# A change to a kernel

A Trainium2 kernel in raw Bass. Each change is traced through the code before it is run; then its result is given, and at the end why.

## The inputs

From the reference program:

~~~python
kernel_name = 'mk_cond_seq_d4_seqx_r8_014b35'
~~~

The reference program's inputs, by name, type and shape:

~~~text
x: float32 [128, 32, 256]
itok_B_1_2: int32 [128]
itok_B_17_1546: int32 [128]
_lenS: int32 [128]
L0_cond_W_down: float32 [3, 256, 128]
L0_cond_b_down: float32 [3, 128]
L0_cond_W_up: float32 [3, 128, 256]
L0_cond_b_up: float32 [3, 256]
L0_cond_gamma: float32 [3, 256]
L0_cond_beta: float32 [3, 256]
L1_cond_Wq: float32 [256, 256]
L1_cond_Wk: float32 [256, 256]
L1_cond_Wv: float32 [256, 256]
L1_cond_Wp: float32 [256, 256]
L1_cond_bp: float32 [256]
L1_cond_cW1: float32 [256, 1024]
L1_cond_cb1: float32 [1024]
L1_cond_cW2: float32 [1024, 256]
L1_cond_cb2: float32 [256]
L1_cond_mW1: float32 [512, 1024]
L1_cond_mb1: float32 [1024]
L1_cond_mW2: float32 [1024, 256]
L1_cond_mb2: float32 [256]
L2_cond_Wq: float32 [256, 256]
L2_cond_Wk: float32 [256, 256]
L2_cond_Wv: float32 [256, 256]
L2_cond_Wp: float32 [256, 256]
L2_cond_bp: float32 [256]
L2_cond_cW1: float32 [256, 1024]
L2_cond_cb1: float32 [1024]
L2_cond_cW2: float32 [1024, 256]
L2_cond_cb2: float32 [256]
L2_cond_mW1: float32 [512, 1024]
L2_cond_mb1: float32 [1024]
L2_cond_mW2: float32 [1024, 256]
L2_cond_mb2: float32 [256]
L3_cond_W_down: float32 [3, 256, 128]
L3_cond_b_down: float32 [3, 128]
L3_cond_W_up: float32 [3, 128, 256]
L3_cond_b_up: float32 [3, 256]
L3_cond_ln_w: float32 [3, 256]
L3_cond_ln_b: float32 [3, 256]
~~~

## The kernel

This version passes the check below. Parts that the changes do not touch are left out, as marked.

~~~python
from contextlib import ExitStack
import concourse.bass as bass
from concourse import mybir
F32 = mybir.dt.float32
F32R = mybir.dt.float32r
I32 = mybir.dt.int32
ALU = mybir.AluOpType
ACT = mybir.ActivationFunctionType
AXX = mybir.AxisListType.X
P = 128
HI, LO = 0, 1
SIDE = (5, 6, 7)
NEG = -3.0e38
EPS = 1e-5
def build(nc, x, role_ids, codes, l0, l1, l2, l3, out):
    NB, S, H = x.shape
    R, _, K = l0["W_down"].shape
    HID = l1["cW1"].shape[1]
    KT = H // P
    MT = HID // P
    T = 512
    G = T // P
    CB = T // S
    NC = NB * S // T
    QB = P // S
    TILES = 2 * MT
    SCALE = float(H) ** -0.5
# ... lines 28 to 32 left out
    with ctx:
        def sb(name, shape, dt=F32):
            return ctx.enter_context(nc.sbuf_tensor(name, shape, dt))
        def sem(name):
            return ctx.enter_context(nc.semaphore(name))
        w_m = sb("w_m", [P, 2, KT, H], F32R)
        w_vp = sb("w_vp", [P, 2, KT, H], F32R)
        w_c1 = sb("w_c1", [P, 2, KT, HID], F32R)
        w_c2 = sb("w_c2", [P, 2, MT, H], F32R)
        w_m1 = sb("w_m1", [P, 2, 2 * KT, HID], F32R)
        w_m2 = sb("w_m2", [P, 2, MT, H], F32R)
        e_down = sb("e_down", [P, 2, KT, R, K], F32R)
        e_up = sb("e_up", [P, 2, R, H], F32R)
        stage = sb("stage", [P, 4, 512])
        ident = sb("ident", [P, P])
        ident_r = sb("ident_r", [P, P], F32R)
        block_mask = sb("block_mask", [P, P])
        mask_f = sb("mask_f", [P, R, NB])
        mask_r = sb("mask_r", [64, NB])
        mask_t = sb("mask_t", [P, R, NB // QB])
        one_hot = sb("one_hot", [P, KT, NB])
        g0_sel = sb("g0_sel", [P, KT, NB])
        b0_sel = sb("b0_sel", [P, KT, NB])
        bias = sb("bias", [P, 64])
        up_bias = [sb(f"up_bias{i}", [64, H], F32R) for i in range(2)]
        gb3 = sb("gb3", [64, 2 * H], F32R)
        index = sb("index", [P, 4])
        neg_half = sb("neg_half", [P, G])
        y = sb("y", [P, G, H])
        x_new = sb("x_new", [P, KT, T])
        x_mlp = sb("x_mlp", [P, KT, T])
        x_out = sb("x_out", [P, KT, T])
        x_t = sb("x_t", [P, 2, KT, T], F32R)
        a_t = sb("a_t", [P, 2, KT, T], F32R)
        v_t = sb("v_t", [P, 2, G, H], F32R)
        att = sb("att", [P, 2, KT, T], F32R)
        cms = sb("cms", [P, 2, KT, T], F32R)
        res = sb("res", [P, KT, T])
        gel = sb("gel", [P, 2, T])
# ... lines 72 to 82 left out
        rstd = sb("rstd", [P, G])
        p_t = a_t[:, :, 0, :]
        sel2 = soft
        bank = [ctx.enter_context(nc.psum_tensor(f"bank{i}", [P, 512], F32)) for i in range(8)]
        hid_bank, y_bank = bank[0:3], bank[3:5]
# ... lines 88 to 94 stand in the diff
        prep_pe, prep_act, prep_dve = sem("prep_pe"), sem("prep_act"), sem("prep_dve")
        hid_mm, gelu_done, hid_hi, hid_lo, hid_used = (sem(n) for n in (
            "hid_mm", "gelu_done", "hid_hi", "hid_lo", "hid_used"))
        cms_f, cms_hi, cms_lo, res_done = (sem(n) for n in ("cms_f", "cms_hi", "cms_lo", "res_done"))
        out_sum, out_clip, moved = sem("out_sum"), sem("out_clip"), sem("moved")
        xa_hi, xa_lo, a_mm, a_hi, a_lo = (sem(n) for n in ("xa_hi", "xa_lo", "a_mm", "a_hi", "a_lo"))
        v_mm, v_hi, v_lo, score_mm, soft_dve, exp_done = (sem(n) for n in (
            "v_mm", "v_hi", "v_lo", "score_mm", "soft_dve", "exp_done"))
        p_mm, p_hi, p_lo, att_mm, att_hi, att_lo = (sem(n) for n in (
            "p_mm", "p_hi", "p_lo", "att_mm", "att_hi", "att_lo"))
        xin_mm, xh_hi, xh_lo, down_mm, sel_dve, sel_gelu, h_hi, h_lo = (sem(n) for n in (
            "xin_mm", "xh_hi", "xh_lo", "down_mm", "sel_dve", "sel_gelu", "h_hi", "h_lo"))
        masks_done, up_mm, y_acc, ln_stats, ln_aggr, ln_var, ln_rstd, y_norm = (sem(n) for n in (
            "masks_done", "up_mm", "y_acc", "ln_stats", "ln_aggr", "ln_var", "ln_rstd", "y_norm"))
        xt_mm, x_gamma, x_beta, gb_mm, gb_mul, gb_add = (sem(n) for n in (
            "xt_mm", "x_gamma", "x_beta", "gb_mm", "gb_mul", "gb_add"))
        CB1, MB1, BP, CB2, MB2, BD = 0, MT, 2 * MT, 2 * MT + 2, 2 * MT + 4, 2 * MT + 6
        def bias_col(block, col):
            return bias[:, 32 * block + col:32 * block + col + 1]
        def pieces(expert, layer):
# ... lines 115 to 119 left out
            def wide(w, target):
                rows = w.rearrange("(t p) n -> t p n", p=P)
                return [(rows[t][:, n:n + 512].unsqueeze(1), lambda s, t=t, n=n: target[:, s, t:t + 1, n:n + 512])
                        for t in range(rows.shape[0]) for n in range(0, HID, 512)]
            def narrow(w, target):
                rows = w.rearrange("(t p) n -> p t n", p=P)
                return [(rows[:, t:t + 2, :], lambda s, t=t: target[:, s, t:t + 2, :]) for t in range(0, MT, 2)]
            return (found + wide(layer["cW1"], w_c1) + narrow(layer["cW2"], w_c2)
                    + wide(layer["mW1"], w_m1) + narrow(layer["mW2"], w_m2))
        PIECES = pieces(l0, l1) + pieces(l3, l2)
        NP = len(PIECES) // 2
# ... lines 131 to 140 stand in the diff
        def tok(ap):
            return ap.rearrange("p (b s) -> p b s", s=S)
        def f(ap):
            return ap.bitcast(F32)
        def side(j, first):
            if first:
                t = j + 1 if not isinstance(j, int) or j + 1 < NC else None
                h = j + 2 if not isinstance(j, int) or j + 2 < NC else None
                return j + 1, t, h
            a = j + 1 if not isinstance(j, int) or j + 1 < 2 * NC else None
            t = j - 2 if not isinstance(j, int) or j - 2 >= NC else None
            h = j - 1 if not isinstance(j, int) or NC <= j - 1 < 2 * NC else None
            return a, t, h
        def run_slots(eng, slot):
            slot(-1, True)
            slot(0, True)
            with eng.Fori(1, NC - 2) as j:
# ... lines 158 to 162 left out
            with eng.Fori(NC + 2, 2 * NC - 1) as j:
                slot(j, False)
            for j in range(2 * NC - 1, 2 * NC + 2):
                slot(j, False)
        def has_mlp(j):
            return not isinstance(j, int) or 0 <= j < 2 * NC
        def not_first(j):
            return not isinstance(j, int) or j > 0
# ... lines 171 to 185 stand in the diff
                c = bass.ds(h, 1)
                sp.dma_start(y[:].unsqueeze(1), x_rows[:, c, :, :]).then_inc(x_in, 16)
            def load_mid(a):
                if isinstance(a, int):
                    sp.wait_ge(mid_stored, 16 * (NC if a > NC + 1 else NC - 1))
                sp.wait_ge(moved, a)
                sp.dma_start(x_new[:].unsqueeze(1), scratch.rearrange("c p (t n) -> p c t n", n=T)[:, bass.ds(a - NC, 1), :, :]
                             ).then_inc(mid_in, 16)
            def store_mid(j):
                sp.wait_ge(out_clip, KT * (j + 1))
                sp.dma_start(scratch.rearrange("c p (t n) -> p c t n", n=T)[:, bass.ds(j, 1), :, :],
                             x_out[:].unsqueeze(1)).then_inc(mid_stored, 16)
# ... lines 198 to 229 stand in the diff
                load_piece(i)
            def slot(j, first):
                a, t, h = side(j, first)
                if not first and t is not None:
                    store_out(t)
# ... lines 235 to 248 stand in the diff
                    for i in range(NP + P_C1, NP + P_M1):
                        load_piece(i)
                    store_mid(NC - 1)
# ... lines 252 to 257 stand in the diff
                    load_mid(NC)
                if not first and (not isinstance(j, int) or j + 2 < 2 * NC):
                    load_mid(j + 2)
            slot(0, True)
            with sp.Fori(1, NC - 2) as j:
# ... lines 263 to 267 left out
            with sp.Fori(NC + 2, 2 * NC - 2) as j:
# ... lines 269 to 271 left out
            sp.wait_ge(mid_stored, 16 * NC)
            sp.wait_ge(out_stored, 16 * NC)
        @block.gpsimd
        def _(pool):
# ... lines 276 to 280 left out
            link(pool.memset(ident[:], 0.0))
            link(pool.affine_select(out=ident[:], in_=ident[:], compare_op=ALU.not_equal, fill=1.0, base=0,
# ... lines 283 to 293 left out
            pool.tensor_copy(ident_r[:], ident[:]).then_inc(pool_const, 1)
            def spread_masks(h, c, before):
                if not isinstance(h, int) or h > 0:
                    pool.wait_ge(up_mm, 8 * h)
# ... lines 298 to 304 left out
            def add_beta(t):
                for m in range(KT):
                    pool.wait_ge(x_gamma, KT * t + m + 1)
                    pool.tensor_tensor(tok(x_new[:, m, :]), tok(x_new[:, m, :]), chunk_bc(b0_sel[:, m, :], t),
                                       ALU.add).then_inc(x_beta, 1)
            def residual(j):
                pool.wait_ge(moved, j + 1)
                pool.wait_ge(cms_hi, KT * (j + 1))
                for m in range(KT):
                    pool.wait_ge(cms_lo, KT * j + m + 1)
# ... lines 315 to 321 stand in the diff
            pool.wait_ge(table_step, TABLES)
            pool.wait_ge(pe_const, 2)
            spread_masks(0, 0, None)
            power(0)
            def slot(j, first):
# ... lines 327 to 333 stand in the diff
                    residual(j)
                if h is not None:
                    c = h if first else h - NC
                    spread_masks(h, c, t if not first else None)
                    power(h)
                if isinstance(j, int) and j == NC - 1:
                    pool.wait_ge(hid_used, TILES * j + MT)
                    for i in range(NP + P_EXP, NP + P_C2):
                        split_piece(i)
                    pool.wait_ge(hid_mm, TILES * (j + 1))
                    for i in range(NP + P_C2, NP + P_M1):
                        split_piece(i)
                    pool.wait_ge(hid_used, TILES * (j + 1))
                    for i in range(NP + P_M1, NP + P_M2):
                        split_piece(i)
            run_slots(pool, slot)
# ... lines 350 to 356 stand in the diff
                act.activation((w_m, w_vp)[n][:, HI].rearrange("p t n -> p (t n)"), src[:],
                               ACT.Identity).then_inc(prep_act, 1)
            def hi_head_x(h, first, a):
                if first:
                    for m in range(KT):
# ... lines 362 to 364 left out
                        act.activation(x_t[:, HI, m, :], (S1, S2)[m][:], ACT.Identity).then_inc(xh_hi, 1)
# ... lines 366 to 368 left out
                act.wait_ge(up_mm, 8 * h)
                for m in range(KT):
                    act.activation(x_t[:, HI, m, :], x_out[:, m, :], ACT.Identity).then_inc(xh_hi, 1)
            def head_gelu(h):
# ... lines 373 to 375 left out
                if not isinstance(h, int) or h > 0:
                    act.wait_ge(up_mm, 8 * h)
                act.activation(h_t[:, HI, :], sel[:], ACT.Identity).then_inc(h_hi, 1)
            def hi_att_x(a, first, h_before):
                if first:
                    act.wait_ge(x_beta, KT * (a + 1))
                else:
                    act.wait_ge(mid_in, 16 * (a - NC + 1))
                if not isinstance(a, int) or a > 0:
                    act.wait_ge(v_mm, 2 * a)
                if h_before is not None:
                    act.wait_ge(up_mm, 8 * h_before + 2)
                for m in range(KT):
                    act.activation(x_t[:, HI, m, :], x_new[:, m, :], ACT.Identity).then_inc(xa_hi, 1)
            def hi_a(a):
                for m in range(KT):
                    act.wait_ge(a_mm, KT * a + m + 1)
                    act.activation(a_t[:, HI, m, :], (S2, S0)[m][:], ACT.Identity).then_inc(a_hi, 1)
# ... lines 394 to 396 left out
            def hi_v(a, n):
                act.wait_ge(v_mm, 2 * a + n + 1)
                act.activation(v_t[:, HI, 2 * n:2 * n + 2, :].rearrange("p g n -> p (g n)"), (S2, S0)[n][:],
                               ACT.Identity).then_inc(v_hi, 1)
# ... lines 401 to 403 left out
            def hi_att(a, blk):
                for m in range(KT):
                    act.wait_ge(att_mm, KT * a + m + 1)
                    act.activation(att[:, HI, m, :], (S0, S1)[m][:], ACT.Identity,
                                   bias=bias_col(blk, BP + m)).then_inc(att_hi, 1)
            def gelu(j, n, blk):
# ... lines 410 to 412 left out
                col = CB1 + n if n < MT else MB1 + n - MT
                act.activation(gel[:, n % 2, :], hid_bank[n % 3][:], ACT.Gelu,
                               bias=bias_col(blk, col)).then_inc(gelu_done, 1)
            def hi_cms(j):
                for m in range(KT):
                    act.wait_ge(cms_f, KT * j + m + 1)
                    act.activation(cms[:, HI, m, :], res[:, m, :], ACT.Identity).then_inc(cms_hi, 1)
            def move(a):
                if not isinstance(a, int) or a > 0:
                    act.wait_ge(res_done, KT * a)
                act.wait_ge(xa_lo, KT * (a + 1))
                act.activation(x_mlp[:], x_new[:], ACT.Copy).then_inc(moved, 1)
            def slot(j, first):
                a, t, h = side(j, first)
                blk = 0 if first else 1
                ablk = 0 if first and not (isinstance(j, int) and j == NC - 1) else 1
                startup = isinstance(j, int) and j == -1
                turn = isinstance(j, int) and j == NC - 1
# ... lines 431 to 457 stand in the diff
                        hi_p(a)
                        move(a)
                    if startup and n in (3, 5, 9, 12):
                        for i in {3: range(12, 14), 5: range(14, 16), 9: range(16, 20), 12: range(20, 24)}[n]:
# ... lines 462 to 467 stand in the diff
            hi_prep(0, 0, hid_bank[2])
            head_gelu(0)
            hi_prep(0, 1, hid_bank[1])
            for i in range(8, 12):
                hi_piece(i)
            run_slots(act, slot)
        @block.vector
        def _(dve):
            ids = x_mlp[:, 1, :].bitcast(I32)
            work = res
            dve.memset(gel[:, 0, 0:P], 0.0).then_inc(dve_const, 1)
            for r in (*up_bias, gb3):
                last = dve.memset(f(r[:]), 0.0)
            last.then_inc(dve_const, 1)
# ... lines 482 to 486 left out
            dve.wait_ge(ids_in, 32)
            dve.wait_ge(pool_const, 9 + QB)
            roles, code, tmp = work[:, 0, 0:NB], work[:, 0, NB:2 * NB], work[:, 0, 2 * NB:3 * NB]
            link(dve.tensor_copy(roles, ids[:, 0:NB]))
            link(dve.tensor_copy(code, ids[:, NB:2 * NB]))
            link(dve.tensor_scalar(tmp, roles, 0.0, float(R), ALU.is_lt, ALU.mult))
            link(dve.tensor_tensor(roles, roles, tmp, ALU.add))
            link(dve.tensor_scalar(roles, roles, 0.0, float(R - 1), ALU.max, ALU.min))
            for r in range(R):
# ... lines 496 to 499 left out
            for q in range(QB):
                for r in range(R):
                    link(dve.tensor_copy(mask_t[S * q:S * q + S, r, :],
                                         mask_f[S * q:S * q + S, r, :].rearrange("p (g q) -> p q g", q=QB)[:, q, :]))
            def lo_piece(i):
                dve.wait_ge(w_hi, i + 1)
                dve.tensor_tensor(PIECES[i][1](LO), stage_view(i), f(PIECES[i][1](HI)), ALU.subtract).then_inc(w_lo, 1)
            def prep_copy(k, n, src):
                dve.wait_ge(prep_pe, 4 * k + (1, 1, 3)[n])
                dve.tensor_copy(res[:, (0, 1, 0)[n], :], src[:]).then_inc(prep_dve, 1)
            def prep_lo(k, n, src):
                dve.wait_ge(prep_act, 2 * k + n + 1)
                w = (w_m, w_vp)[n]
                dve.tensor_tensor(w[:, LO].rearrange("p t n -> p (t n)"), src[:],
                                  f(w[:, HI].rearrange("p t n -> p (t n)")), ALU.subtract).then_inc(prep_dve, 1)
            def lo_head_x(h, first):
                for m in range(KT):
                    dve.wait_ge(xh_hi, KT * h + m + 1)
                    src = (S1, S2)[m][:] if first else x_out[:, m, :]
                    dve.tensor_tensor(x_t[:, LO, m, :], src, f(x_t[:, HI, m, :]), ALU.subtract).then_inc(xh_lo, 1)
            def select(h, first, a):
# ... lines 521 to 524 left out
                if not isinstance(h, int) or h > 0:
                    dve.wait_ge(h_lo, h)
                for r in range(R):
                    dve.wait_ge(down_mm, R * h + r + 1)
# ... lines 529 to 531 left out
                    dve.scalar_tensor_tensor(out=tok(to[:]), in0=tok((S1, S2, S0)[r][:]), scalar=bias_col(blk, BD + r),
# ... lines 533 to 540 left out
            UP_BANKS = (S1, S2, S0, S1, S2, S0, S1, S2)
            def accumulate(h, first, steps):
                for u in steps:
                    pair = u % 2
                    dve.wait_ge(up_mm, 8 * h + u + 1)
                    src = UP_BANKS[u]
                    yp = y[:, 2 * pair:2 * pair + 2, :].rearrange("p g n -> p (g n)")
                    if u < 2:
                        if first:
                            dve.wait_ge(x_in, 16 * (h + 1))
                            dve.tensor_tensor(yp, src[:], yp, ALU.add).then_inc(y_acc, 1)
                        else:
                            if not isinstance(h, int) or h > NC:
                                dve.wait_ge(out_stored, 16 * (h - NC))
                            dve.tensor_copy(yp, src[:]).then_inc(y_acc, 1)
                        continue
                    dve.wait_ge(y_acc, 8 * h + u - 1)
                    for i in range(2):
# ... lines 559 to 561 left out
                        last = dve.scalar_tensor_tensor(out=y[:, g, :], in0=src[:, i * H:(i + 1) * H], scalar=m,
# ... lines 563 to 586 left out
            def tail_out(t, gs):
                for g in gs:
                    dve.wait_ge(gb_mm, G * (t - NC) + g + 1)
                    src = (S1, S2, S0, S1)[g]
                    dve.tensor_tensor(y[:, g, :], y[:, g, :], src[:, 0:H], ALU.mult).then_inc(gb_mul, 1)
                    dve.wait_ge(gb_mul, G * (t - NC) + g + 1)
                    dve.tensor_tensor(y[:, g, :], y[:, g, :], src[:, H:2 * H], ALU.add).then_inc(gb_add, 1)
# ... lines 594 to 598 left out
            def lo_a(a):
                for m in range(KT):
                    dve.wait_ge(a_hi, KT * a + m + 1)
                    dve.tensor_tensor(a_t[:, LO, m, :], (S2, S0)[m][:], f(a_t[:, HI, m, :]), ALU.subtract
                                      ).then_inc(a_lo, 1)
            def tiles(ap):
                return ap.rearrange("p (g n) -> p g n", n=P)
            def soft_max(a):
                dve.wait_ge(score_mm, a + 1)
                if not isinstance(a, int) or a > 0:
                    dve.wait_ge(p_mm, a)
                dve.scalar_tensor_tensor(out=tiles(soft[:]), in0=tiles(S1[:]), scalar=SCALE,
# ... lines 611 to 625 left out
            def lo_v(a, n):
                dve.wait_ge(v_hi, 2 * a + n + 1)
                v = v_t[:, :, 2 * n:2 * n + 2, :].rearrange("p s g n -> p s (g n)")
                dve.tensor_tensor(v[:, LO], (S2, S0)[n][:], f(v[:, HI]), ALU.subtract).then_inc(v_lo, 1)
# ... lines 630 to 632 left out
            def lo_att(a, blk):
                for m in range(KT):
                    dve.wait_ge(att_hi, KT * a + m + 1)
                    dve.scalar_tensor_tensor(out=att[:, LO, m, :], in0=(S0, S1)[m][:], scalar=bias_col(blk, BP + m),
                                             in1=f(att[:, HI, m, :]), op0=ALU.add, op1=ALU.subtract
                                             ).then_inc(att_lo, 1)
            def split_hidden(j, n):
# ... lines 640 to 644 left out
                dve.tensor_copy(hid[:, HI, n % 3, :], gel[:, n % 2, :]).then_inc(hid_hi, 1)
                dve.wait_ge(hid_hi, TILES * j + n + 1)
                dve.tensor_tensor(hid[:, LO, n % 3, :], gel[:, n % 2, :], f(hid[:, HI, n % 3, :]), ALU.subtract
                                  ).then_inc(hid_lo, 1)
            def cms_sum(j, first, blk):
# ... lines 650 to 653 left out
                if isinstance(j, int) and j == NC - 1:
                    dve.wait_ge(prep_pe, 8)
                for m in range(KT):
                    dve.scalar_tensor_tensor(out=tok(res[:, m, :]), in0=tok(y_bank[m][:]), scalar=bias_col(blk, CB2 + m),
                                             in1=chunk_bc(one_hot[:, m, :], c), op0=ALU.add, op1=ALU.add
                                             ).then_inc(cms_f, 1)
            def cms_split(j):
                for m in range(KT):
                    dve.wait_ge(cms_hi, KT * j + m + 1)
                    dve.tensor_tensor(cms[:, LO, m, :], res[:, m, :], f(cms[:, HI, m, :]), ALU.subtract
                                      ).then_inc(cms_lo, 1)
            def finish(j, first, blk):
                dve.wait_ge(hid_used, TILES * (j + 1))
                dve.wait_ge(res_done, KT * (j + 1))
                if first or (isinstance(j, int) and j == NC):
                    if not_first(j):
                        dve.wait_ge(mid_stored, 16 * j)
                else:
                    dve.wait_ge(xh_lo, KT * j)
                for m in range(KT):
                    dve.scalar_tensor_tensor(out=x_out[:, m, :], in0=y_bank[m][:], scalar=bias_col(blk, MB2 + m),
                                             in1=res[:, m, :], op0=ALU.add, op1=ALU.add).then_inc(out_sum, 1)
                for m in range(KT):
                    dve.wait_ge(out_sum, KT * j + m + 1)
                    dve.tensor_scalar(x_out[:, m, :], x_out[:, m, :], 0.0, 1.0, ALU.max, ALU.min
                                      ).then_inc(out_clip, 1)
            def slot(j, first):
                a, t, h = side(j, first)
                blk = 0 if first else 1
                startup = isinstance(j, int) and j == -1
                turn = isinstance(j, int) and j == NC - 1
                ablk = 0 if first and not turn else 1
                mlp = has_mlp(j)
                for n in range(TILES):
# ... lines 688 to 722 stand in the diff
                    if n == 9 and a is not None:
                        lo_p(a)
                    if h is not None:
                        if n == 10:
                            select(h, first, a)
# ... lines 728 to 732 left out
                    if startup and n in (3, 5, 9, 12):
                        for i in {3: range(12, 14), 5: range(14, 16), 9: range(16, 20), 12: range(20, 24)}[n]:
                            lo_piece(i)
# ... lines 736 to 738 left out
                    moments(h)
                if mlp:
                    finish(j, first, blk)
                if h is not None:
                    normalize(h)
            dve.wait_ge(pe_const, 1)
            link(dve.tensor_copy(bias[:], y_bank[0][:, 0:64]))
            lo_head_x(0, True)
            for i in range(4):
                lo_piece(i)
            dve.wait_ge(pe_const, 2)
            link(dve.tensor_copy(g0_sel[:].rearrange("p m b -> p (m b)"), y_bank[1][:, 0:KT * NB]))
            link(dve.tensor_copy(b0_sel[:].rearrange("p m b -> p (m b)"), y_bank[1][:, KT * NB:2 * KT * NB]))
            for to, raw in ((up_bias[0], x_new[:, 1, 0:H]), (up_bias[1], x_new[:, 1, H:2 * H]), (gb3, x_new[:, 0, :])):
                link(dve.tensor_copy(to[0:R, :], raw[0:R, :]))
                link(dve.tensor_copy(to[32:32 + R, :], raw[32:32 + R, :]))
                link(dve.tensor_tensor(to[32:32 + R, :], raw[32:32 + R, :], f(to[32:32 + R, :]), ALU.subtract))
            for i in range(4, 8):
                lo_piece(i)
            select(0, True, None)
            prep_copy(0, 0, hid_bank[0])
            prep_copy(0, 1, hid_bank[1])
            prep_lo(0, 0, hid_bank[2])
            lo_h(0)
            accumulate(0, True, (0, 1, 2, 3))
            prep_copy(0, 2, hid_bank[0])
            accumulate(0, True, (4, 5, 6, 7))
            moments(0)
            prep_lo(0, 1, hid_bank[1])
            normalize(0)
            for i in range(8, 12):
                lo_piece(i)
            run_slots(dve, slot)
        @block.tensor
        def _(pe):
            def mm3(dst, w, v, start, stop):
                pe.matmul(dst, w(HI), v(HI), start=start, stop=False)
                pe.matmul(dst, w(HI), v(LO), start=False, stop=False)
                return pe.matmul(dst, w(LO), v(HI), start=False, stop=stop)
            def cols(i, n=P):
                return slice(i * n, (i + 1) * n)
            def c1(j, n, weights):
# ... lines 781 to 786 left out
                if weights is not None and n == 0:
                    pe.wait_ge(w_lo, weights + P_C1)
                for k in range(KT):
                    last = mm3(hid_bank[n % 3][:], lambda s: w_c1[:, s, k, cols(n)], lambda s: att[:, s, k, :],
# ... lines 791 to 799 left out
            def c2(j, n, weights):
                if n == 0 and not_first(j):
                    pe.wait_ge(out_sum, KT * j)
                if n == 0 and weights is not None:
                    pe.wait_ge(w_lo, weights + P_C2)
                down2(j, n, w_c2)
            def m2(j, n, weights):
                if n == 0:
                    pe.wait_ge(cms_f, KT * (j + 1))
                    if weights is not None:
                        pe.wait_ge(w_lo, weights + P_M2)
                down2(j, n + MT, w_m2)
            def m1a(j, n, weights):
                pe.wait_ge(gelu_done, TILES * j + n + MT - 2)
                if n == 0 and weights is not None:
                    pe.wait_ge(w_lo, weights + P_M1)
                for k in range(KT):
                    mm3(hid_bank[(n + MT) % 3][:], lambda s: w_m1[:, s, k, cols(n)], lambda s: att[:, s, k, :],
                        k == 0, False)
            def m1b(j, n):
                if n == 0:
                    pe.wait_ge(cms_lo, KT * (j + 1))
                for k in range(KT):
                    last = mm3(hid_bank[(n + MT) % 3][:], lambda s: w_m1[:, s, KT + k, cols(n)],
                               lambda s: cms[:, s, k, :], False, k == KT - 1)
                last.then_inc(hid_mm, 1)
            def a_proj(a, t, first):
                pe.wait_ge(xa_lo, KT * (a + 1))
                for m in range(KT):
                    if t is not None and not first:
                        pe.wait_ge(gb_add, G * (t - NC) + 2 + m)
                    for k in range(KT):
                        last = mm3((S2, S0)[m][:], lambda s: w_m[:, s, k, cols(m)], lambda s: x_t[:, s, k, :],
                                   k == 0, k == KT - 1)
                    last.then_inc(a_mm, 1)
            def scores(a, t, first):
                pe.wait_ge(a_lo, KT * (a + 1))
                if t is not None and not first:
                    pe.wait_ge(gb_add, G * (t - NC + 1))
                for g in range(G):
                    for k in range(KT):
                        last = mm3(S1[:, cols(g)], lambda s: a_t[:, s, k, cols(g)], lambda s: x_t[:, s, k, cols(g)],
                                   k == 0, k == KT - 1)
                last.then_inc(score_mm, 1)
            def v_proj(a, n):
                if n == 0:
                    pe.wait_ge(a_lo, KT * (a + 1))
                for i in range(2):
                    g = 2 * n + i
                    for k in range(KT):
                        last = mm3((S2, S0)[n][:, cols(i, H)], lambda s: x_t[:, s, k, cols(g)],
                                   lambda s: w_vp[:, s, k, :], k == 0, k == KT - 1)
                last.then_inc(v_mm, 1)
            def p_turn(a):
                pe.wait_ge(soft_dve, 6 * (a + 1))
                pe.wait_ge(v_lo, 2 * (a + 1))
                for g in range(G):
                    last = pe.transpose(S0[:, cols(g)], soft[:, cols(g)], ident[:])
                last.then_inc(p_mm, 1)
            def att_v(a, h):
                pe.wait_ge(p_lo, a + 1)
                for m in range(KT):
                    if h is not None:
                        pe.wait_ge(y_acc, 8 * h + 6 + m)
                    for g in range(G):
                        last = mm3((S0, S1)[m][:, cols(g)], lambda s: v_t[:, s, g, cols(m)],
                                   lambda s: p_t[:, s, cols(g)], True, True)
                    last.then_inc(att_mm, 1)
            def x_turn(h, a):
                pe.wait_ge(x_in, 16 * (h + 1))
                if a is not None:
                    pe.wait_ge(soft_dve, 6 * a + 1)
                for m in range(KT):
                    if m == 1 and a is not None:
                        pe.wait_ge(v_lo, 2 * a + 1)
                    for g in range(G):
                        last = pe.transpose((S1, S2)[m][:, cols(g)], y[:, g, cols(m)], ident[:])
                    last.then_inc(xin_mm, 1)
            def expert_down(h, a, t, first):
                pe.wait_ge(xh_lo, KT * (h + 1))
                for r in range(R):
# ... lines 881 to 889 left out
                    for k in range(KT):
                        last = mm3((S1, S2, S0)[r][:], lambda s: e_down[:, s, k, r, :], lambda s: x_t[:, s, k, :],
                                   k == 0, k == KT - 1)
                    last.then_inc(down_mm, 1)
            def expert_up(h, steps, first):
                for u in steps:
                    dst = (S1, S2, S0, S1, S2, S0, S1, S2)[u]
# ... lines 897 to 904 left out
                    for i in range(2):
                        g = 2 * (u % 2) + i
                        if u >= 2:
                            last = mm3(dst[:, cols(i, H)], lambda s: h_t[:, s, cols(g)],
                                       lambda s: e_up[:, s, u // 2 - 1, :], True, True)
                            continue
                        last = pe.matmul(dst[:, cols(i, H)], masks[:, cols(g)], up_bias[0 if first else 1][:],
                                         start=True, stop=first)
                        if not first:
                            for k in range(KT):
                                for s in (HI, LO):
                                    last = pe.matmul(dst[:, i * H + k * P:i * H + (k + 1) * P], x_t[:, s, k, cols(g)],
                                                     ident_r[:], start=False, stop=(k == KT - 1 and s == LO))
                    last.then_inc(up_mm, 1)
            def tail_turn(t):
                for m in range(KT):
                    for g in range(G):
                        if m == 0:
                            pe.wait_ge(y_norm, G * t + g + 1)
                        last = pe.transpose((S1, S2)[m][:, cols(g)], y[:, g, cols(m)], ident[:])
                    last.then_inc(xt_mm, 1)
            def tail_rows(t, gs):
                for g in gs:
                    if g == 0:
                        pe.wait_ge(y_norm, G * (t + 1))
                    if g == 3:
# ... lines 931 to 946 stand in the diff
                                         right[:, cols(d, H)], start=(d == 0), stop=(d == KT - 1))
                last.then_inc(prep_pe, 1)
            def slot(j, first):
                a, t, h = side(j, first)
                mlp = has_mlp(j)
                turn = isinstance(j, int) and j == NC - 1
                weights = (j // NC) * NP if isinstance(j, int) and j in (0, NC) else None
                for n in range(MT):
                    if mlp:
                        c1(j, n, weights)
# ... lines 957 to 994 stand in the diff
                    m1a(j, 2, None)
                for n in range(MT):
                    if mlp:
                        if n >= 3:
# ... lines 999 to 1019 left out
            pe.wait_ge(bias_in, 16 * 12)
            pe.transpose(y_bank[0][:, 0:64], gel[0:64, 0, 0:P], ident[0:64, 0:64]).then_inc(pe_const, 1)
            x_turn(0, None)
            pe.wait_ge(rows_in, 16 * 10)
            pe.wait_ge(table_step, TABLES)
            for n in range(2 * KT):
                last = pe.matmul(y_bank[1][:, cols(n)], x_mlp[0:R, 0, cols(n)], mask_r[0:R, :], start=True, stop=True)
# ... lines 1027 to 1039 stand in the diff
            run_slots(pe, slot)
_INS = ["x", "itok_B_1_2", "itok_B_17_1546"]
_EXPERT = {"W_down": "W_down", "b_down": "b_down", "W_up": "W_up", "b_up": "b_up"}
_L0 = dict(_EXPERT, gamma="gamma", beta="beta")
_L3 = dict(_EXPERT, gamma="ln_w", beta="ln_b")
_ATT = ("Wq", "Wk", "Wv", "Wp", "bp", "cW1", "cb1", "cW2", "cb2", "mW1", "mb1", "mW2", "mb2")
def kernel(**inputs):
# ... lines 1047 to 1052 left out
    def given(name):
        a = _np.ascontiguousarray(inputs[name])
        arrays[f"in_{name}_dram"] = a
        return nc.dram_tensor(f"in_{name}_dram", a.shape, _mybir.dt.from_np(a.dtype), kind="ExternalInput").ap()
    x, role_ids, codes = (given(n) for n in _INS)
    l0 = {k: given(f"L0_cond_{v}") for k, v in _L0.items()}
    l1 = {k: given(f"L1_cond_{k}") for k in _ATT}
    l2 = {k: given(f"L2_cond_{k}") for k in _ATT}
    l3 = {k: given(f"L3_cond_{v}") for k, v in _L3.items()}
    out = nc.dram_tensor("out_0_dram", x.shape, _mybir.dt.float32, kind="ExternalOutput").ap()
    build(nc, x, role_ids, codes, l0, l1, l2, l3, out)
    r = _run(nc, [arrays], core_ids=[0])
    return r.results[0]["out_0_dram"]
~~~

## The check

Each version is built for the chip and then run in the instruction-level simulator with its race detector on. The run must end, and the outputs must be finite and agree with the reference within bounds. A version can fail by a data race, a semaphore race, a deadlock, NaN or inf, wrong values, a read of memory that it has not written, or a refusal by the build. The simulator fills memory that was never written with NaN and refuses most reads of bytes that still belong to an earlier tile. The race detector takes semaphore waits and drains, with what follows from them, as order. Queue order serves between TensorE's matmuls and transposes, except in the row-tile case below; on another engine it does not order a compute instruction's write after an earlier compute instruction's read, whatever the distance. It also counts as data races, when nothing orders them, two engines on one PSUM bank and 32-partition quadrant, reads included; two matmuls from different row tiles of one tiling mode into one bank and quadrant; and two Pool instructions in which different Q7 cores both read or both write the same 16 partitions, the cores being counted from each operand's start partition. A wait on an engine's compute instruction covers its earlier compute instructions. Most reads of SBUF or PSUM bytes last written under another tensor's name are refused, padding included.

## Change 1, to the kernel above

~~~diff
--- before.py
+++ after.py
@@ -88,7 +88,7 @@
         S0, S1, S2 = (bank[i] for i in SIDE)
         ids_in, rows_in, bias_in = sem("ids_in"), sem("rows_in"), sem("bias_in")
         stage_in = [sem(f"stage_in{i}") for i in range(4)]
-        raw_in, x_in, mid_in = sem("raw_in"), sem("x_in"), sem("mid_in")
+        x_in, mid_in = sem("x_in"), sem("mid_in")
         mid_stored, out_stored = sem("mid_stored"), sem("out_stored")
         pool_const, dve_const, pe_const = sem("pool_const"), sem("dve_const"), sem("pe_const")
         w_hi, w_lo, table_step = sem("w_hi"), sem("w_lo"), sem("table_step")
@@ -131,10 +131,21 @@
         P_EXP, P_C1, P_C2, P_M1, P_M2 = 4, 8, 12, 20, 24
         assert NP == P_M2
         TABLES = 5 + R + 1 + KT + QB * R
+        RAWS = 4
+        LOADS = NP + RAWS
+        def load_of(i):
+            return i // NP * LOADS + i % NP + (RAWS if i % NP >= P_EXP else 0)
+        def raw_load(k, n):
+            return k * LOADS + P_EXP + n
+        def stage_at(load, src):
+            a, b = src.shape[1], src.shape[2]
+            return stage[:, load % 4, 0:a * b].rearrange("p (a b) -> p a b", b=b)
         def stage_view(i):
-            src = PIECES[i][0]
-            a, b = src.shape[1], src.shape[2]
-            return stage[:, i % 4, 0:a * b].rearrange("p (a b) -> p a b", b=b)
+            return stage_at(load_of(i), PIECES[i][0])
+        def loaded(eng, load):
+            eng.wait_ge(stage_in[load % 4], 16 * (load // 4 + 1))
+        def raw(k, n):
+            return stage[:, raw_load(k, n) % 4, :]
         def chunk_bc(table, c):
             part = table[:, bass.ds(c * CB, CB)] if not isinstance(c, int) else table[:, c * CB:c * CB + CB]
             return part.unsqueeze(2).broadcast_to([table.shape[0], CB, S])
@@ -171,15 +182,23 @@
         block = ctx.enter_context(nc.Block())
         @block.sync
         def _(sp):
+            def wait_place(load):
+                if load < 4:
+                    return
+                k, n = divmod(load - 4, LOADS)
+                if P_EXP <= n < P_EXP + RAWS:
+                    sp.wait_ge(prep_pe, 4 * k + (1, 1, 3, 4)[n - P_EXP])
+                else:
+                    sp.wait_ge(w_lo, k * NP + n + 1 - (RAWS if n >= P_EXP else 0))
             def load_piece(i):
-                if i >= 4:
-                    sp.wait_ge(w_lo, i - 3)
-                sp.dma_start(stage_view(i), PIECES[i][0]).then_inc(stage_in[i % 4], 16)
-            def load_raw(n, w, k):
-                if n >= 2:
-                    sp.wait_ge(prep_pe, 4 * k + 1)
-                sp.dma_start(x_out[:, n % 2, :].rearrange("p (t n) -> p t n", n=H),
-                             w.rearrange("(t p) n -> p t n", p=P)).then_inc(raw_in, 16)
+                wait_place(load_of(i))
+                sp.dma_start(stage_view(i), PIECES[i][0]).then_inc(stage_in[load_of(i) % 4], 16)
+            def load_raws(k, layer):
+                for n, name in enumerate(("Wq", "Wk", "Wv", "Wp")):
+                    load = raw_load(k, n)
+                    src = layer[name].rearrange("(t p) n -> p t n", p=P)
+                    wait_place(load)
+                    sp.dma_start(stage_at(load, src), src).then_inc(stage_in[load % 4], 16)
             def load_x(h):
                 if not isinstance(h, int) or h > 0:
                     sp.wait_ge(xt_mm, KT * h)
@@ -198,32 +217,11 @@
             def store_out(t):
                 sp.wait_ge(gb_add, G * (t - NC + 1))
                 sp.dma_start(out_rows[:, bass.ds(t - NC, 1), :, :], y[:].unsqueeze(1)).then_inc(out_stored, 16)
-            ids = x_mlp[:, 1, :].bitcast(I32)
-            sp.dma_start(ids[:, 0:NB], role_ids.partition_broadcast(P)).then_inc(ids_in, 16)
-            sp.dma_start(ids[:, NB:2 * NB], codes.partition_broadcast(P)).then_inc(ids_in, 16)
             load_x(0)
-            for i in range(4):
+            for i in range(P_EXP):
                 load_piece(i)
-            sp.wait_ge(dve_const, 2)
-            for i, (l, e) in enumerate(((l1, l0), (l2, l3))):
-                for col, name in ((CB1, "cb1"), (MB1, "mb1"), (BP, "bp"), (CB2, "cb2"), (MB2, "mb2")):
-                    v = l[name].rearrange("(m p) -> m p", p=P)
-                    sp.dma_start(gel[32 * i + col:32 * i + col + v.shape[0], 0, 0:P], v).then_inc(bias_in, 16)
-                sp.dma_start(gel[32 * i + BD:32 * i + BD + R, 0, 0:P], e["b_down"]).then_inc(bias_in, 16)
-            for n, name in enumerate(("Wq", "Wk")):
-                load_raw(n, l1[name], 0)
-            sp.dma_start(x_mlp[0:R, 0, 0:H], l0["gamma"]).then_inc(rows_in, 16)
-            sp.dma_start(x_mlp[0:R, 0, H:2 * H], l0["beta"]).then_inc(rows_in, 16)
-            for q in (0, 32):
-                sp.dma_start(x_new[q:q + R, 0, 0:H], l3["gamma"]).then_inc(rows_in, 16)
-                sp.dma_start(x_new[q:q + R, 0, H:2 * H], l3["beta"]).then_inc(rows_in, 16)
-                sp.dma_start(x_new[q:q + R, 1, 0:H], l0["b_up"]).then_inc(rows_in, 16)
-                sp.dma_start(x_new[q:q + R, 1, H:2 * H], l3["b_up"]).then_inc(rows_in, 16)
-            for i in range(4, 8):
-                load_piece(i)
-            for n, name in ((2, "Wv"), (3, "Wp")):
-                load_raw(n, l1[name], 0)
-            for i in range(8, 16):
+            load_raws(0, l1)
+            for i in range(P_EXP, 16):
                 load_piece(i)
             load_x(1)
             for i in range(16, NP):
@@ -235,14 +233,6 @@
                 if first and (not isinstance(j, int) or j + 2 < NC):
                     load_x(j + 2)
                 if isinstance(j, int) and j == NC - 1:
-                    for n, name in enumerate(("Wq", "Wk")):
-                        if n == 0:
-                            sp.wait_ge(mid_stored, 16 * (NC - 1))
-                        load_raw(n, l2[name], 1)
-                    for i in range(NP, NP + P_EXP):
-                        load_piece(i)
-                    for n, name in ((2, "Wv"), (3, "Wp")):
-                        load_raw(n, l2[name], 1)
                     for i in range(NP + P_EXP, NP + P_C1):
                         load_piece(i)
                     load_mid(NC + 1)
@@ -252,6 +242,10 @@
                     for i in range(NP + P_M1, NP + P_M2):
                         load_piece(i)
                     return
+                if isinstance(j, int) and j == NC - 2:
+                    for i in range(NP, NP + P_EXP):
+                        load_piece(i)
+                    load_raws(1, l2)
                 if first:
                     store_mid(j)
                 if isinstance(j, int) and j == NC - 2:
@@ -315,7 +309,7 @@
                     pool.tensor_tensor(res[:, m, :], res[:, m, :], x_mlp[:, m, :], ALU.add).then_inc(res_done, 1)
             def split_piece(i):
                 src = stage_view(i)
-                pool.wait_ge(stage_in[i % 4], 16 * (i // 4 + 1))
+                loaded(pool, load_of(i))
                 pool.tensor_copy(PIECES[i][1](HI), src).then_inc(w_hi, 1)
                 pool.wait_ge(w_hi, i + 1)
                 pool.tensor_tensor(PIECES[i][1](LO), src, f(PIECES[i][1](HI)), ALU.subtract).then_inc(w_lo, 1)
@@ -327,7 +321,8 @@
                 a, t, h = side(j, first)
                 if first and t is not None:
                     add_beta(t)
-                if isinstance(j, int) and j == NC - 1:
+                if isinstance(j, int) and j == NC - 2:
+                    pool.wait_ge(up_mm, 8 * NC)
                     for i in range(NP, NP + P_EXP):
                         split_piece(i)
                 if has_mlp(j):
@@ -350,7 +345,7 @@
         @block.scalar
         def _(act):
             def hi_piece(i):
-                act.wait_ge(stage_in[i % 4], 16 * (i // 4 + 1))
+                loaded(act, load_of(i))
                 act.activation(PIECES[i][1](HI), stage_view(i), ACT.Identity).then_inc(w_hi, 1)
             def hi_prep(k, n, src):
                 act.wait_ge(prep_pe, 4 * k + (2, 4)[n])
@@ -431,27 +426,26 @@
                 mlp = has_mlp(j)
                 h_before = j - 2 if not first and (not isinstance(j, int) or j >= NC + 2) else None
                 for n in range(TILES):
-                    if n == 2 and a is not None:
+                    if n == 3 and a is not None:
                         hi_att_x(a, not ablk, h_before)
                     if n == 12 and h is not None:
                         head_gelu(h)
                     if n == MT and a is not None:
                         exps(a)
                     if n == MT:
-                        if a is not None:
-                            hi_v(a, 0)
                         if mlp:
                             hi_cms(j)
                         if a is not None:
+                            hi_v(a, 0)
                             hi_v(a, 1)
                     if mlp:
                         gelu(j, n, blk)
                     if n == 1 and turn:
                         hi_prep(1, 0, S0)
-                    if n == 3 and a is not None:
+                    if n == 3 and turn:
+                        hi_prep(1, 1, S2)
+                    if n == 4 and a is not None:
                         hi_a(a)
-                    if n == 5 and turn:
-                        hi_prep(1, 1, S2)
                     if n == 8 and h is not None:
                         hi_head_x(h, first, a)
                     if n == 9 and a is not None:
@@ -462,6 +456,22 @@
                             hi_piece(i)
                 if a is not None:
                     hi_att(a, ablk)
+            ids = x_mlp[:, 1, :].bitcast(I32)
+            act.dma_start(ids[:, 0:NB], role_ids.partition_broadcast(P)).then_inc(ids_in, 16)
+            act.dma_start(ids[:, NB:2 * NB], codes.partition_broadcast(P)).then_inc(ids_in, 16)
+            act.wait_ge(dve_const, 1)
+            for i, (l, e) in enumerate(((l1, l0), (l2, l3))):
+                act.dma_start(gel[32 * i + BD:32 * i + BD + R, 0, 0:P], e["b_down"]).then_inc(bias_in, 16)
+                for col, name in ((CB1, "cb1"), (MB1, "mb1"), (BP, "bp"), (CB2, "cb2"), (MB2, "mb2")):
+                    v = l[name].rearrange("(m p) -> m p", p=P)
+                    act.dma_start(gel[32 * i + col:32 * i + col + v.shape[0], 0, 0:P], v).then_inc(bias_in, 16)
+            act.dma_start(x_mlp[0:R, 0, 0:H], l0["gamma"]).then_inc(rows_in, 16)
+            act.dma_start(x_mlp[0:R, 0, H:2 * H], l0["beta"]).then_inc(rows_in, 16)
+            for q in (0, 32):
+                act.dma_start(x_new[q:q + R, 0, 0:H], l3["gamma"]).then_inc(rows_in, 16)
+                act.dma_start(x_new[q:q + R, 0, H:2 * H], l3["beta"]).then_inc(rows_in, 16)
+                act.dma_start(x_new[q:q + R, 1, 0:H], l0["b_up"]).then_inc(rows_in, 16)
+                act.dma_start(x_new[q:q + R, 1, H:2 * H], l3["b_up"]).then_inc(rows_in, 16)
             hi_head_x(0, True, None)
             for i in range(8):
                 hi_piece(i)
@@ -688,35 +698,35 @@
                     if n == MT:
                         if a is not None:
                             soft_norm(a)
-                            lo_v(a, 0)
                         if mlp:
                             cms_sum(j, first, blk)
                             cms_split(j)
                         if a is not None:
+                            lo_v(a, 0)
                             lo_v(a, 1)
                     if mlp:
                         split_hidden(j, n)
-                    if n == 1 and t is not None:
+                    if n == 2 and t is not None:
                         if first:
                             tail_gamma(t)
                         else:
                             tail_out(t, (0, 1))
-                    if n == 2 and t is not None and not first:
+                    if n == 3 and t is not None and not first:
                         tail_out(t, (2, 3))
                     if n == 0 and turn:
                         prep_copy(1, 0, S1)
                         prep_copy(1, 1, S2)
                     if n == 1 and turn:
                         prep_lo(1, 0, S0)
-                    if n == 2 and a is not None:
+                    if n == 2 and turn:
+                        prep_copy(1, 2, S1)
+                    if n == 3 and turn:
+                        prep_lo(1, 1, S2)
+                    if n == 3 and a is not None:
                         lo_att_x(a)
-                    if n == 3 and a is not None:
+                    if n == 4 and a is not None:
                         lo_a(a)
-                    if n == 4 and turn:
-                        prep_copy(1, 2, S1)
-                    if n == 5 and turn:
-                        prep_lo(1, 1, S2)
-                    if n == 5 and a is not None:
+                    if n == 6 and a is not None:
                         soft_max(a)
                     if n == 8 and h is not None:
                         lo_head_x(h, first)
@@ -931,16 +941,18 @@
                         pe.wait_ge(gb_add, G * (t - NC) + 1)
                     pe.matmul((S1, S2, S0, S1)[g][:], masks[:, cols(g)], gb3[:], start=True, stop=True
                               ).then_inc(gb_mm, 1)
-            def prep_turn(k, n, dst, wait):
-                pe.wait_ge(raw_in, 64 * k + wait)
+            def prep_turn(k, n, dst):
+                loaded(pe, raw_load(k, n))
                 for d in range(KT):
                     for i in range(KT):
                         last = pe.transpose(dst[:, d * H + i * P:d * H + (i + 1) * P],
-                                            x_out[:, n % 2, i * H + d * P:i * H + (d + 1) * P], ident[:])
+                                            raw(k, n)[:, i * H + d * P:i * H + (d + 1) * P], ident[:])
                 return last
             def prep_product(k, n, dst):
                 pe.wait_ge(prep_dve, 5 * k + (2, 4)[n])
-                right = (res[:, 1, :], x_out[:, 1, :])[n]
+                if n == 1:
+                    loaded(pe, raw_load(k, 3))
+                right = (res[:, 1, :], raw(k, 3))[n]
                 for i in range(KT):
                     for d in range(KT):
                         last = pe.matmul(dst[:, cols(i, H)], res[:, 0, d * H + i * P:d * H + (i + 1) * P],
@@ -957,38 +969,35 @@
                         if n >= 2:
                             c2(j, n - 2, weights)
                     if turn and n == 0:
-                        prep_turn(1, 0, S1, 32)
-                        prep_turn(1, 1, S2, 32).then_inc(prep_pe, 1)
+                        prep_turn(1, 0, S1)
+                        prep_turn(1, 1, S2).then_inc(prep_pe, 1)
                     if turn and n == 1:
                         prep_product(1, 0, S0)
-                    if n == 1 and t is not None:
+                    if turn and n == 2:
+                        prep_turn(1, 2, S1).then_inc(prep_pe, 1)
+                    if turn and n == 3:
+                        prep_product(1, 1, S2)
+                    if n == 2 and t is not None:
                         if first:
                             tail_turn(t)
                         else:
                             tail_rows(t, (0, 1))
-                    if n == 2 and t is not None and not first:
+                    if n == 3 and t is not None and not first:
                         tail_rows(t, (2, 3))
-                    if n == 3 and a is not None:
+                    if n == 4 and a is not None:
                         if turn:
-                            pe.wait_ge(prep_dve, 5 + 3)
+                            pe.wait_ge(prep_dve, 5 + 5)
                         a_proj(a, t, first)
-                    if turn and n == 4:
-                        prep_turn(1, 2, S1, 64).then_inc(prep_pe, 1)
-                    if turn and n == 5:
-                        pe.wait_ge(a_lo, KT * a + 1)
-                        prep_product(1, 1, S2)
-                    if n == 5 and a is not None:
+                    if n == 6 and a is not None:
                         scores(a, t, first)
                 if mlp:
                     m1a(j, 0, weights)
                     c2(j, 6, None)
+                    c2(j, 7, None)
                 if a is not None:
-                    if turn:
-                        pe.wait_ge(prep_dve, 5 + 5)
                     v_proj(a, 0)
                 if mlp:
                     m1a(j, 1, None)
-                    c2(j, 7, None)
                 if a is not None:
                     v_proj(a, 1)
                 if mlp:
@@ -1027,13 +1036,13 @@
             last.then_inc(pe_const, 1)
             pe.wait_ge(w_lo, P_EXP)
             expert_down(0, None, None, True)
-            prep_turn(0, 0, hid_bank[0], 32)
-            prep_turn(0, 1, hid_bank[1], 32).then_inc(prep_pe, 1)
+            prep_turn(0, 0, hid_bank[0])
+            prep_turn(0, 1, hid_bank[1]).then_inc(prep_pe, 1)
             prep_product(0, 0, hid_bank[2])
             pe.wait_ge(table_step, TABLES + 3 + 9)
             expert_up(0, (0, 1, 2, 3), True)
             pe.wait_ge(prep_dve, 3)
-            prep_turn(0, 2, hid_bank[0], 64).then_inc(prep_pe, 1)
+            prep_turn(0, 2, hid_bank[0]).then_inc(prep_pe, 1)
             expert_up(0, (4, 5, 6, 7), True)
             prep_product(0, 1, hid_bank[1])
             pe.wait_ge(prep_dve, 5)
~~~

### Trace

1. The diff, hunk by hunk.
 - Semaphores: `raw_in` is removed.
 - Helpers: `RAWS`, `LOADS = 28`, `load_of`, `raw_load`, `stage_at`, `loaded` and `raw`. The raw Wq/Wk/Wv/Wp tiles move from `x_out` to the four `stage` slots.
 - SP: `wait_place`, `load_piece`, `load_raws`. The small loads leave SP, and startup order becomes pieces 0..3, raws, pieces 4..15. Pieces 24..27 and the second raws move from slot NC-1 to NC-2.
 - Pool: `split_piece` uses `loaded`. Pieces 24..27 are split in slot NC-2 after `up_mm >= 8*NC`.
 - ACT: `hi_piece` uses `loaded`. `hi_att_x` moves to n=3, `hi_a` to n=4, `hi_prep(1,1)` to n=3, and `hi_v(a,0)` goes after `hi_cms`. The id, bias and row DMAs are issued here.
 - DVE: tail, prep, `lo_att_x`, `lo_a`, `soft_max` and `lo_v` are shifted.
 - PE: `prep_turn` and `prep_product` read `stage`. Tails, prep, `a_proj` and `scores` are shifted, and `c2(j,7)` comes earlier.

2. Numbers. `(S1, S2)[m]` and the `P_*` constants give KT=2, H=256, MT=8, TILES=16, NP=24. `load_of` maps pieces 0..3 to loads 0..3, 4..23 to 8..27, 24..27 to 28..31, and 28..47 to 36..55. Raws are loads 4..7 and 32..35. Each load number occurs once, SP issues them in that order, and slot is load%4. `loaded` for load 10 waits `stage_in[2] >= 48`, the third load of slot 2. The counts are consistent.

3. Shape and legality of the raws. The source is [128, 2, 256], so `stage_at` takes a*b = 512 floats, exactly one slot. `raw(k, n)` is [P, 512] fp32, like the old `x_out[:, n % 2, :]`. The PE reads follow `loaded(pe, ...)`, so written bytes are read.

4. Does `wait_place` protect the previous tenant? For load 8 it tests load 4 (raw 0) and waits `prep_pe >= 1`. PE increments that after both first turns, so the slot is free. For load 10 the tenant is load 6, raw 2 (Wv): divmod(6, 28) = (0, 6), giving `prep_pe >= 3`. For load 11 it is raw 3, giving `prep_pe >= 4`. The increments are `prep_turn(0,1)` = 1, `prep_product(0,0)` = 2, `prep_turn(0,2)` = 3, `prep_product(0,1)` = 4. No slot is overwritten early. Whether 3 can arrive in time is a separate question.

5. The ACT small DMAs. An ACT-issued DMA is HWDGE, a legal issuer per the Trainium skill's DMA page. `act.wait_ge(dve_const, 1)` orders the gel DMAs after the gel memset. They land in rows 0..24 and 32..56, disjoint per DMA, and 12 increments meet `16 * 12`. Rows give 2+8 = 10 increments, meeting `16 * 10`. The second `dve_const` memsets touch `up_bias` and `gb3`, which no DMA writes. PE's start is not held back here.

6. Startup traced by engine. SP issues loads 0..3. `load_raws(0, l1)` waits w_lo 1, 2, 3, 4 in turn. ACT runs `hi_piece(0..3)` and DVE runs `for i in range(4): lo_piece(i)`, so these are met and loads 4..7 go out. SP then reaches piece 4 (load 8, `prep_pe >= 1`), piece 5 (load 9, `prep_pe >= 1`) and piece 6 (load 10, `prep_pe >= 3`).

7. PE in startup: `pe.wait_ge(w_lo, P_EXP)`, `expert_down(0, ...)`, then the two `prep_turn` calls, so `prep_pe` = 1. Loads 8 and 9 go out. PE next enters `prep_product(0, 0, hid_bank[2])`, whose first line waits `prep_dve >= 2`.

8. Who raises `prep_dve` to 2? `prep_copy(0, 0, ...)` and `prep_copy(0, 1, ...)` on DVE. DVE's program places these after `for i in range(4, 8): lo_piece(i)` and `select(0, True, None)`. `lo_piece(6)` waits `w_hi >= 7`.

9. Who raises `w_hi` to 7? ACT's `hi_piece(6)`, inside `for i in range(8): hi_piece(i)`. Its `loaded(act, load_of(6))` waits `stage_in[2] >= 48`, which is load 10. SP holds load 10 at `prep_pe >= 3`.

10. Can `prep_pe` reach 3 by another route? Only `prep_turn` and `prep_product` on PE increment it. Value 2 needs `prep_product(0,0)`, which needs `prep_dve` 2, behind `lo_piece(6)`. PE is stopped with the semaphore at 1. The cycle is SP (load 10) → PE (`prep_product(0,0)`) → DVE (`lo_piece(6)`) → ACT (`hi_piece(6)`) → SP. There is a second tie: value 3 also follows `pe.wait_ge(prep_dve, 3)`, which needs `prep_lo(0,0)` and so ACT's `hi_prep(0,0)`, placed after `hi_piece(7)`. Pool does not split pieces below 24, so it cannot supply `w_hi`. Every link is printed, and no timing avoids it.

11. Was the cycle present before? The old `load_piece(6)` waited `w_lo >= 3`, and old raws sat in `x_out`, so pieces 4..7 did not depend on prep. The new dependency comes from sharing the slots.

12. The turn, if reached. In slot NC-2 SP's loads 32..35 wait w_lo 25..28. Pool gives these after `add_beta(NC-1)` and `up_mm >= 8*NC`, whose last head is in slot NC-3. No cycle appears, and that wait frees the expert weights. In slot NC-1 `prep_turn(1,2,S1)` follows the product that waited prep_dve 7, so both copies are done. `prep_product(1,1,S2)` waits 9, and `a_proj` waits 10, covering the last readers of S0 and S2. The `prep_dve` order copy, copy, lo, copy, lo still holds.

13. The steady slot. `tail_turn` at n=2 feeds `tail_gamma`, `add_beta`, `hi_att_x` before gelu(3), `lo_att_x` at n=3, then `a_proj` after c1(4). `hi_a` follows gelu(4), which c1(4) already supplied. `scores` at n=6 waits for a_lo. `c2(j,7)` needs split 7, behind `soft_max`, whose scores are already issued. `cms_sum` needs c2(7), now before `v_proj`. These close.

14. Forecast: startup stops with SP at load 10, ACT at `hi_piece(6)`, DVE at `lo_piece(6)` and PE at `prep_product(0,0)`. This is certain on every schedule and comes before any shifted slot runs. No race was found among the startup accesses before it. A deadlock is expected.

Verdict before the run: it deadlocks (chance of passing: 2 in 100).

### Result

The version deadlocked.

~~~text
DeadlockException: Deadlock detected!
simulate(): machine quiescent with 45 timeline(s) still parked — deadlock:
  core 0 I-1568: parked on SemWait { wait: SyncWait { sync_type: semaphore, id: 114, ant_name: Some("w_hi"), wait_mode: sem_ge_imm, wait_value: Some(7), wait_reg: None }, receive_overhead_ns: 7 }
  core 0 I-282: parked on SemWait { wait: SyncWait { sync_type: semaphore, id: 162, ant_name: Some("ln_var"), wait_mode: sem_ge_imm, wait_value: Some(1), wait_reg: None }, receive_overhead_ns: 35 }
[cut]
~~~

## Trying a fix

Steps 6 to 10 found this fault: the parked wait for `w_hi` at 7 is the one in `lo_piece(6)`. The `ln_var` wait likely stands downstream, and the message is cut. Pieces 6 and 7 must come after both startup products on ACT and DVE.

~~~diff
--- before.py
+++ after.py
@@ -474,10 +474,10 @@
                 act.dma_start(x_new[q:q + R, 1, H:2 * H], l3["b_up"]).then_inc(rows_in, 16)
             hi_head_x(0, True, None)
-            for i in range(8):
+            for i in range(6):
                 hi_piece(i)
             hi_prep(0, 0, hid_bank[2])
             head_gelu(0)
             hi_prep(0, 1, hid_bank[1])
-            for i in range(8, 12):
+            for i in range(6, 12):
                 hi_piece(i)
             run_slots(act, slot)
@@ -764,5 +764,5 @@
                 link(dve.tensor_copy(to[32:32 + R, :], raw[32:32 + R, :]))
                 link(dve.tensor_tensor(to[32:32 + R, :], raw[32:32 + R, :], f(to[32:32 + R, :]), ALU.subtract))
-            for i in range(4, 8):
+            for i in range(4, 6):
                 lo_piece(i)
             select(0, True, None)
@@ -777,5 +777,5 @@
             prep_lo(0, 1, hid_bank[1])
             normalize(0)
-            for i in range(8, 12):
+            for i in range(6, 12):
                 lo_piece(i)
             run_slots(dve, slot)
~~~

Pieces 4 and 5 need only `prep_pe` 1. The preparation then reaches 4 without pieces 6 and 7 of `w_c1`, and loads 10 and 11 go out before ACT and DVE ask for pieces 6 to 11. Piece order and every count stay, and `c1` still waits for `w_lo` 8. The remaining risk is a second fault in the shifted slots or the turn, which the deadlock hid and part of whose code is left out. Chance of passing: 80 in 100.

The patched version passed the check.

The run confirms that no cycle is left in startup, and that the shifted slots and the turn pass in the simulator; the patched version was not run on a chip. The patch cures the fault and gives up only the early split of pieces 6 and 7. "Pieces 6 and 7 must come after both startup products" is too strong for piece 6: load 10 needs `prep_pe` 3, which the Wv turn raises before the second product. The `ln_var` reading guessed at left-out lines.

## Why change 1 failed

The deciding rule comes from the code: each engine's program blocks at an unmet wait, so where the increment that would meet it can come only after that wait, directly or through other engines, the wait is never met. Before the change the early loops were safe because the raws went to `x_out`, and `load_piece(6)` waited only for `w_lo` 3. The Trainium skill's page on debugging hangs lists an unsatisfiable set of semaphore waits as a cause, so a chip would hang too (not run).

The trace in hindsight. The forecast was right, and by the real cause. Steps 4 and 6 to 10 decided it, and they hold.

The failing run settled the startup doubt but stopped before the code of steps 12 and 13. Those steps rest partly on left-out lines; the patched version keeps that code and supports them in the simulator. Step 11 named the sharing of the slots, and the patch keeps that sharing while changing only when pieces 6 and 7 are consumed.

To carry over. When loads are merged into a shared ring of slots, take each reload's wait for the former tenant and check that no engine on the path to that release first waits, directly or through another engine, for the reload itself or for anything that the loading engine issues after it. Do this for the straight-line startup code of every engine as well as for the loop.
